# A change to a kernel

A Trainium2 kernel in raw Bass. Each change is traced through the code before it is run; then its result is given, and at the end why.

## The inputs

From the reference program:

~~~python
kernel_name = 'mk_gnn_ffn_d2_gnn_r8_707b2c'
~~~

The reference program's inputs, by name, type and shape:

~~~text
x: float32 [6250, 256]
src: int32 [206250]
dst: int32 [206250]
edge_weight: float32 [206250]
L0_gnn_W: float32 [256, 256]
L0_gnn_att_src: float32 [4, 64]
L0_gnn_att_dst: float32 [4, 64]
L0_gnn_bias: float32 [256]
L0_ffn_Wr: float32 [256, 8]
L0_ffn_br: float32 [8]
L0_ffn_ln_g: float32 [8, 256]
L0_ffn_ln_b: float32 [8, 256]
L0_ffn_W1: float32 [8, 256, 1024]
L0_ffn_b1: float32 [8, 1024]
L0_ffn_W2: float32 [8, 1024, 256]
L0_ffn_b2: float32 [8, 256]
L1_gnn_W1: float32 [256, 256]
L1_gnn_b1: float32 [256]
L1_gnn_W2: float32 [256, 256]
L1_gnn_b2: float32 [256]
L1_ffn_W_gat: float32 [256, 16]
L1_ffn_att_src: float32 [4, 4]
L1_ffn_att_dst: float32 [4, 4]
L1_ffn_b_gat: float32 [16]
L1_ffn_ln_gamma: float32 [16]
L1_ffn_ln_beta: float32 [16]
L1_ffn_W1: float32 [4, 256, 512]
L1_ffn_b1: float32 [4, 512]
L1_ffn_W2: float32 [4, 512, 256]
L1_ffn_b2: float32 [4, 256]
L1_ffn_edge_index: int32 [2, 131072]
~~~

## The kernel

This version passes the check below. Parts that the changes do not touch are left out, as marked.

~~~python
from contextlib import ExitStack
import concourse.bass as bass
from concourse import mybir
F32 = mybir.dt.float32
I32 = mybir.dt.int32
U32 = mybir.dt.uint32
ALU = mybir.AluOpType
ACT = mybir.ActivationFunctionType
AX = mybir.AxisListType
P = 128
N = 6250
D = 256
NB = -(-N // P)
NP = NB * P
# ... lines 15 to 17 left out
HEADS = 4
# ... lines 19 to 22 left out
GRP = 8
RINGS = 4
# ... lines 25 to 48 left out
    def sem(self, name):
        self.sems.append(self.layer.enter_context(self.nc.semaphore(name)))
        return self.sems[-1]
# ... lines 52 to 73 left out
class Scope:
# ... lines 75 to 83 left out
    def ps(self, name, shape, dt=F32):
        return self.ctx.enter_context(self.nc.psum_tensor(name, shape, dt))
    def block(self):
        return self.ctx.enter_context(self.nc.Block())
def at_least(eng, sem, value):
    if not isinstance(value, int) or value > 0:
        eng.wait_ge(sem, value)
# ... lines 91 to 107 left out
        self.eng, self.sem, self.n = eng, sem, 0
    def __call__(self, ins, sem=None):
# ... lines 110 to 120 left out
    sh.X = sh.sb("X", [P, NB, D])
    sh.ident = sh.sb("ident", [P, P])
    sh.iota = sh.sb("iota", [P, P])
    sh.ones = sh.sb("ones", [P, P])
    sh.tri = sh.sb("tri", [P, P])
    sh.valid = sh.sb("valid", [P, NB])
    sh.lane = sh.sb("lane", [P, 1])
    s_x, s_cst, s_pre = sh.sem("x_loaded"), sh.sem("constants"), sh.sem("memsets")
    sh.x_ready = (s_x, 7 * 16)
# ... lines 130 to 156 left out
    def __init__(self, sh, sc, tag, mean_rstd, x_ready=None):
        self.sh, self.out, self.x_ready = sh, mean_rstd, x_ready
# ... lines 159 to 181 left out
        _, _, s_sq, s_ve, _ = self.sems
# ... lines 183 to 193 left out
def project_nodes(sh, tag, stats, weight, ncols, att=None, table=None, table_cols=0, keep=None, keep_from=0,
                  stats2=None, zero=None, sort=None, count=0, clear=None, turned_rows=None,
                  fetch=None):
# ... lines 197 to 347 left out
def plan_steps(sh, first_dst, edges, planned, planned_block, stats):
    nc = sh.nc
    s = {n: sh.sem(f"plan_{n}") for n in ("first", "iota", "op", "start", "sums", "tile", "float", "turned", "out",
# ... lines 351 to 356 left out
    with Scope(nc) as sc:
# ... lines 358 to 369 left out
        RAW = sc.sb("plan_RAW", [P, NA, SCH, P], I32)
        RF = sc.sb("plan_RF", [P, 2, SCH, P])
# ... lines 372 to 387 left out
        def _(pool):
            for out, pattern, mult in ((PI, [[0, 1]], 1), (ROW, [[1, NS]], 0), (COL, [[P, SCH]], 1)):
                pool.iota(out[:, :], pattern, base=0, channel_multiplier=mult,
                          allow_small_or_imprecise_dtypes=True).then_inc(s["iota"], 1)
            pool.wait_ge(s["tile"], 1)
            for c in range(SCH):
                for a in range(NA):
                    rows = RAW[:, a, c, :] if a < 2 else RAW[:, a, c, :].bitcast(F32)
# ... lines 396 to 398 left out
        def _(v):
# ... lines 400 to 403 left out
            v.wait_ge(s["iota"], 3)
# ... lines 405 to 420 left out
            for bk in range(NBK):
# ... lines 422 to 426 left out
                for a in range(NA):
                    v.wait_ge(s["turned"], bk * NA + a + 1)
# ... lines 429 to 438 left out
        def _(pe):
# ... lines 440 to 444 left out
            for bk in range(NBK):
                for a in range(NA):
# ... lines 447 to 453 left out
                    for c in range(bk * BK, min(SCH, bk * BK + BK)):
                        rows = RF[:, a, c, :] if a < 2 else RAW[:, a, c, :].bitcast(F32)
                        m = pe.transpose(pT[n % 2][:, (c - bk * BK) * P:(c - bk * BK + 1) * P], rows, sh.ident[:, :])
                    m.then_inc(s["turned"], 1)
# ... lines 458 to 460 left out
        self.sh, self.src_t, self.dst_t, self.slots = sh, src_t, dst_t, slots
# ... lines 462 to 482 left out
        self.sh, self.tag, self.src, self.rounds0 = sh, tag, (planned_block, first_dst), rounds0
# ... lines 484 to 532 left out
def graph_pass(sh, tag, planned, planned_block, table, width, acc, acc_zeroed, gather_done, rounds0, keep=None, gmax=None,
# ... lines 534 to 544 left out
        names += ["sum", "tiles", "room"]
# ... lines 546 to 548 left out
    with Scope(nc) as sc:
# ... lines 550 to 563 left out
        G = sc.sb(f"{tag}_G", [P, RINGS, GRP, width])
        S = sc.sb(f"{tag}_S", [P, RINGS, GRP, P])
# ... lines 566 to 569 left out
        if attend:
# ... lines 571 to 574 left out
            ARG = sc.sb(f"{tag}_ARG", [P, 2, GRP, HEADS])
# ... lines 576 to 578 left out
            pF = sc.ps(f"{tag}_pF", [P, 512])
            pN = pF[:, 256:256 + P]
# ... lines 581 to 613 left out
        def gathered(eng, rnd, r):
            eng.wait_ge(gather_done[r], (rnd + rounds0 + 1) * 16 * GRP)
        def turned(k):
# ... lines 617 to 625 left out
        def _(sp):
# ... lines 627 to 633 left out
            if not attend:
                sp.dma_start(WT[:, :], planned[2]).then_inc(s["loaded"], 16)
                with sp.Fori(0, TG - AHEAD) as g:
                    sums = sp.value_load(tables.summed(g), min_val=1, max_val=2 * SG)
                    sp.wait_ge(s["sum"], sums)
                    sp.sem_inc(s["room"], 1)
        @block.gpsimd
        def _(pool):
            pool.wait_ge(s["loaded"], n_loads)
            def step_attending(k):
# ... lines 644 to 646 left out
                for u in range(GRP):
                    pool.indirect_dma_start(G[:, r, u, :], None, table, bass.IndirectOffsetOnAxis(
                        ap=IDX[:, k * GRP + u:k * GRP + u + 1].bitcast(U32), axis=0)).then_inc(gather_done[r], 16)
                    if u == HG - 1:
                        pool.wait_ge(gather_done[r], (k // RINGS + rounds0) * 16 * GRP + 16 * HG)
            def step_placing(g):
                r = g % RINGS
                at_least(pool, s["room"], g - AHEAD + 1)
                for u in range(GRP):
                    pool.indirect_dma_start(G[:, r, u, :], None, table, bass.IndirectOffsetOnAxis(
                        ap=IDX[:, g * GRP + u:g * GRP + u + 1].bitcast(U32), axis=0)).then_inc(gather_done[r], 16)
                    if u == HG - 1:
                        pool.wait_ge(gather_done[r], (g // RINGS + rounds0) * 16 * GRP + 16 * HG)
# ... lines 660 to 674 left out
        def _(v):
            v.wait_ge(s["loaded"], n_loads)
            v.wait_ge(*acc_zeroed)
            def prepare(r):
                if r == 0:
                    v.tensor_scalar(sort.PAIR[:, :, 0], SRC, N - 1, None, ALU.min).then_inc(s["prep"], 1)
                    v.tensor_scalar(TI, DST, P - 1, None, ALU.bitwise_and).then_inc(s["prep"], 1)
                    v.tensor_copy(KEY[:, :], sh.iota[:, 0:NB + 1]).then_inc(s["prep"], 1)
# ... lines 683 to 722 left out
            def onehots(rnd, r):
# ... lines 724 to 726 left out
                v.tensor_tensor(S[:, r], pN.unsqueeze(1).broadcast_to([P, GRP, P]),
                                REL[:, bass.ds(k * GRP, GRP)].unsqueeze(2).broadcast_to([P, GRP, P]),
                                ALU.is_equal).then_inc(s["onehot"], 1)
            def onehot(rnd, r, u):
# ... lines 731 to 734 left out
                v.tensor_scalar(S[:, r, u, :], sh.iota[:, :], rel, WT[:, bass.ds(k * GRP + u, 1)],
                                ALU.is_equal, ALU.mult).then_inc(s["onehot"], 1)
            def node_sums(blk):
                return acc[:, bass.ds(blk, 1), :].rearrange("p a d -> p (a d)")
            def add(k, u, blk):
# ... lines 740 to 743 left out
                v.tensor_tensor(node_sums(blk), pM[u % BANKS][:, 0:width], node_sums(blk), ALU.add).then_inc(s["added"], 1)
            def add_of_half(rnd, r, u, blk):
                k = rnd * RINGS + r
                if u % HG == 0:
                    v.wait_ge(s["sum"], k * 2 + u // HG + 1)
# ... lines 749 to 755 left out
            def step_attend(rnd, r, phase=None, b=None):
                k = rnd * RINGS + r
                par = r % 2
# ... lines 759 to 768 left out
                def product(q):
                    rows = G[:, r, 2 * q:2 * q + 2, 0:D].rearrange("p u (h q) -> p u h q", h=HEADS)
                    fac = factors(par)[:, 2 * q:2 * q + 2, :].unsqueeze(3).broadcast_to([P, 2, HEADS, D // HEADS])
                    v.tensor_tensor(rows, rows, fac, ALU.mult).then_inc(s["gp"], 1)
# ... lines 773 to 776 left out
                v.tensor_tensor(Z[:, par, 0], G[:, r, :, D:D + HEADS], pA[:, par], ALU.add).then_inc(s["z"], 1)
                v.tensor_tensor(Z[:, par, 1], gmax[:, :].unsqueeze(1).broadcast_to([P, GRP, HEADS]), pA[:, par],
                                ALU.add).then_inc(s["z"], 1)
                v.wait_ge(s["z"], k * 2 + 2)
                v.scalar_tensor_tensor(L[:, par].rearrange("p a u h -> p (a u h)"), Z[:, par].rearrange("p a u h -> p (a u h)"),
                                       SLOPE, Z[:, par].rearrange("p a u h -> p (a u h)"),
                                       ALU.mult, ALU.max).then_inc(s["lr"], 1)
                add_before(0)
                if ahead:
                    v.wait_ge(s["onehot"], k + 3)
                v.wait_ge(s["lr"], k + 1)
                v.tensor_tensor(ARG[:, par], L[:, par, 0], L[:, par, 1], ALU.subtract).then_inc(s["arg"], 1)
# ... lines 789 to 799 left out
            def step_weighted(rnd, r):
                blk = load_registers(v, regs, BLK, (rnd * RINGS + r) * GRP)
                for u in range(GRP):
                    if not last(rnd, r):
                        onehot(*after(rnd, r), u)
                    add_of_half(rnd, r, u, blk[u])
            if attend:
                v.tensor_copy(pN, sh.iota[:, :]).then_inc(s["iota"], 1)
                v.tensor_copy(p1, sh.ones[:, 0:1]).then_inc(s["iota"], 1)
                v.wait_ge(s["iota"], 2)
# ... lines 810 to 815 left out
            else:
                for u in range(GRP):
                    onehot(0, 0, u)
                over_groups(v, step_weighted)
            v.wait_ge(s["added"], NS)
        if not attend:
            @block.scalar
            def _(a):
                with a.Fori(0, SG) as k:
                    landed = [a.value_load(tables.landed(k, j), min_val=1, max_val=2 * SG * 16 * GRP) for j in range(RINGS)]
                    for done, count in zip(gather_done, landed):
                        a.wait_ge(done, count)
                    a.sem_inc(s["tiles"], 1)
        if attend:
            @block.scalar
            def _(a):
                def copy(k):
                    a.wait_ge(s["part"], turned(k))
# ... lines 834 to 840 left out
                def step(rnd, r, phase=None, b=None):
                    k = rnd * RINGS + r
                    sorting = phase in ("count", "rank") and r % 2 == 0
                    a.wait_ge(s["arg"], k + 1)
                    at_least(a, s["gp"], k * HG)
                    a.activation(factors(r % 2), ARG[:, r % 2], ACT.Exp).then_inc(s["p"], 1)
                    a.activation(G[:, r, :, D:D + HEADS], ARG[:, r % 2], ACT.Exp).then_inc(s["pcol"], 1)
# ... lines 848 to 861 left out
        def _(pe):
# ... lines 863 to 866 left out
            def transposes(k, r):
                at_least(pe, s["copied"], k)
                pe.wait_ge(s["onehot"], k + 1)
                for u in range(GRP):
                    m = pe.transpose(pT[:, u, :], S[:, r, u, :], sh.ident[:, :])
# ... lines 872 to 880 left out
            def pair_sums(k, r, pair):
                if pair == 0:
                    pe.wait_ge(s["pcol"], k + 1)
                pe.wait_ge(s["gp"], k * PAIRS + pair + 1)
                at_least(pe, s["added"], k * GRP + 2 * pair + 2 - BANKS)
                for u in (2 * pair, 2 * pair + 1):
                    m = pe.matmul(pM[u % BANKS][:, 0:width], S[:, r, u, :], G[:, r, u, :], start=True, stop=True)
# ... lines 888 to 905 left out
            def step_weighted(rnd, r):
# ... lines 907 to 909 left out
                pe.wait_ge(s["onehot"], (k + 1) * GRP)
                for half in range(2):
                    at_least(pe, s["added"], (k - 2) * GRP + (half + 1) * HG)
                    for u in range(half * HG, (half + 1) * HG):
                        rows = G[:, :, :, :].rearrange("p r u d -> p (r u) d")[:, bass.ds(at[u], 1), :]
                        m = pe.matmul(pM[r % 2 * 2 + half][:, u % HG, :], S[:, r, u, :], rows.rearrange("p a d -> p (a d)"),
                                      start=True, stop=True)
                    m.then_inc(s["sum"], 1)
# ... lines 918 to 926 left out
def table_maximum(sh, tag, keep, col, gmax):
    nc = sh.nc
    s = {n: sh.sem(f"{tag}_{n}") for n in ("max", "turned", "diag", "spread", "done")}
    with Scope(nc) as sc:
# ... lines 931 to 933 left out
        pM = sc.ps(f"{tag}_pM", [HEADS, P])
        pG = sc.ps(f"{tag}_pG", [P, HEADS])
        block = sc.block()
        @block.vector
        def _(v):
# ... lines 939 to 943 left out
            v.wait_ge(s["turned"], 1)
# ... lines 945 to 951 left out
        def _(pe):
            pe.wait_ge(s["max"], 2)
            pe.transpose(pM[:, :], M[:, :], sh.ident[:, :]).then_inc(s["turned"], 1)
            pe.wait_ge(s["diag"], 2)
            pe.matmul(pG[:, :], sh.ones[0:HEADS, :], DG[:, :], start=True, stop=True).then_inc(s["spread"], 1)
def self_factor(sh, v, a, s, keep, col, gmax, Z, PS):
    def on_vector():
        av, dv = keep[:, :, col:col + HEADS], keep[:, :, col + HEADS:col + 2 * HEADS]
        v.tensor_tensor(Z[:, 0], av, dv, ALU.add).then_inc(s, 1)
        v.tensor_tensor(Z[:, 1], gmax[:, :].unsqueeze(1).broadcast_to([P, NB, HEADS]), dv, ALU.add).then_inc(s, 1)
# ... lines 962 to 966 left out
    def on_scalar():
        a.wait_ge(s, 4)
        a.activation(PS[:, :, :], PS[:, :, :], ACT.Exp).then_inc(s, 1)
    return on_vector, on_scalar
def finish_attention(sh, tag, acc, table, keep, gmax, bias, x, sort, count):
# ... lines 972 to 977 left out
    with Scope(nc) as sc:
# ... lines 979 to 981 left out
        H = sc.sb(f"{tag}_H", [P, 2, U7, D])
# ... lines 983 to 1003 left out
        def _(v):
# ... lines 1005 to 1009 left out
            def spread(ap):
                return ap.unsqueeze(3).broadcast_to([P, U7, HEADS, D // HEADS])
# ... lines 1012 to 1015 left out
            def stage(it, n):
# ... lines 1017 to 1027 left out
                elif n == 3:
                    v.tensor_tensor(sums, sums, B[:, :].unsqueeze(1).broadcast_to([P, U7, D]), ALU.add).then_inc(s["op"], 1)
# ... lines 1030 to 1039 left out
def finish_weighted(sh, tag, acc, stats, w1t, w2t, b1, b2, sort, count):
# ... lines 1041 to 1043 left out
    with Scope(nc) as sc:
# ... lines 1045 to 1052 left out
        pO = sc.ps(f"{tag}_pO", [P, 4, 2, D])
        pT = [sc.ps(f"{tag}_pT{j}", [P, 2, KC, P]) for j in range(2)]
# ... lines 1055 to 1089 left out
        def _(pe):
            def turn(it, u):
# ... lines 1092 to 1094 left out
                for j, rows in enumerate((XR, SR)):
                    for c in range(KC):
                        m = pe.transpose(pT[u % 2][:, j, c, :], rows[:, u, c * P:(c + 1) * P], sh.ident[:, :])
# ... lines 1098 to 1113 left out
        def _(v):
# ... lines 1115 to 1130 left out
            def outputs(it):
# ... lines 1132 to 1134 left out
                v.tensor_tensor(O[:, :, :], pall, B[:, 0, :].unsqueeze(1).broadcast_to([P, U7, D]), ALU.add).then_inc(s["op"], 1)
# ... lines 1136 to 1155 left out
class DenseExperts:
    E, H = 4, 512
    HC = H // P
    def __init__(self, sh, layer, tag, w1, b1, w2, b2, ys):
        self.sh, self.src, self.ys = sh, (w1, b1, w2, b2), ys
        E, HC = self.E, self.HC
        self.XT = layer.sb(f"{tag}_XT", [P, NB, KC, P])
        self.W1 = layer.sb(f"{tag}_W1", [P, E, KC, self.H])
        self.W2 = layer.sb(f"{tag}_W2", [P, E, HC, D])
        self.B2 = layer.sb(f"{tag}_B2", [P, E, D])
        self.B1 = layer.sb(f"{tag}_B1", [E * HC, P])
        self.B1T = layer.sb(f"{tag}_B1T", [P, E * HC])
        self.GT = layer.sb(f"{tag}_GT", [P, 2, HC, P])
# ... lines 1169 to 1180 left out
    def psum(self, pH, pY):
        self.pH, self.pY = pH, pY
    def by_w1(self, pe, i, e):
        q = i * self.E + e
        n = len(self.pH)
        at_least(pe, self.s["gelu"], (q + 1 - n) * self.HC)
        for c in range(self.HC):
            for k in range(KC):
                m = pe.matmul(self.pH[e % n][:, c, :], self.W1[:, e, k, c * P:(c + 1) * P],
                              self.XT[:, bass.ds(i, 1), k, :].rearrange("p a m -> p (a m)"), start=(k == 0), stop=(k == KC - 1))
        m.then_inc(self.s["h"], 1)
    def by_w2(self, pe, i, e):
        q = i * self.E + e
        n = len(self.pY)
        at_least(pe, self.s["yc"], q + 1 - n)
        pe.wait_ge(self.s["gelu"], (q + 1) * self.HC)
        for c in range(self.HC):
            m = pe.matmul(self.pY[e % n][:, 0:D], self.GT[:, e % 2, c, :], self.W2[:, e, c, :], start=(c == 0),
                          stop=(c == self.HC - 1))
        m.then_inc(self.s["y"], 1)
    def gelu(self, a, i, e):
# ... lines 1202 to 1204 left out
        for c in range(self.HC):
            a.activation(self.GT[:, e % 2, c, :], self.pH[e % len(self.pH)][:, c, :], ACT.Gelu,
                         bias=self.B1T[:, e * self.HC + c:e * self.HC + c + 1]).then_inc(self.s["gelu"], 1)
    def add_b2(self, v, i, e):
# ... lines 1209 to 1211 left out
        v.tensor_tensor(self.Y[:, e, :], self.pY[e % len(self.pY)][:, 0:D], self.B2[:, e, :], ALU.add).then_inc(self.s["yc"], 1)
# ... lines 1213 to 1215 left out
def load_slots(sh, tag, sort, slot, offset_of, keep, ad_at, dense):
    s = {n: sh.sem(f"{tag}_{n}") for n in ("row", "op", "ge", "sums", "done", "loaded")}
    C = NTS // 4
    E = dense.E
    with Scope(sh.nc) as sc:
# ... lines 1221 to 1226 left out
        pB = sc.ps(f"{tag}_pB", [P, 4, 512])
        block = sc.block()
        @block.gpsimd
        def _(pool):
            pool.iota(ROW[:, :], [[1, NTS]], base=0, channel_multiplier=0,
# ... lines 1232 to 1240 left out
        def _(v):
            then = Chain(v, s["op"])
            v.wait_ge(dense.s["b1_turned"], 1)
            v.tensor_copy(dense.B1T[:, :], pB[:, 0, 0:E * dense.HC]).then_inc(dense.s["b1"], 1)
# ... lines 1245 to 1257 left out
        def _(pe):
            dense.wait_loaded(pe)
            n = E * dense.HC
            pe.transpose(pB[:, 0, 0:n], dense.B1[:, :], sh.ident[0:n, 0:n]).then_inc(dense.s["b1_turned"], 1)
            pe.wait_ge(dense.s["b1"], 1)
            pe.wait_ge(s["ge"], 1)
            for q in range(4):
                m = pe.matmul(pB[:, q, 0:C], sh.ones[0:NB, :], GE[:, q * C:(q + 1) * C], start=True, stop=True)
            m.then_inc(s["sums"], 1)
def slot_pass(sh, tag, sort, slot, offset_of, table, ad_at, gmax, pS_all, dense, slot_rows, gather_done, rounds0):
    nc = sh.nc
    EX = 4
    HE = HEADS * EX
    width = HE + HEADS
    STEP = 2 * RINGS
    FULL = SGF // STEP
    E = dense.E
    PAIRS = [[0], [1, 2], [3], [4, 5], [6], [7, 8], [9], [10, 11]]
    REST = [[0], [1], [2], [3], [], []]
    NPAIR = sum(len(x) for x in PAIRS)
    CH = -(-NTS // P)
    s = {n: sh.sem(f"{tag}_{n}") for n in ("iota", "onehot", "sum", "turned", "ad", "z", "lr", "arg", "p", "pcol", "gp",
                                           "zeroed", "slots_turned", "slots_copied", "slots_stored")}
    s_rows = [sh.sem(f"{tag}_rows{r}") for r in range(RINGS)]
    with Scope(nc) as sc:
        G = sc.sb(f"{tag}_G", [P, RINGS, GRP, width])
        S = sc.sb(f"{tag}_S", [P, RINGS, GRP, P])
        pairs_flat = sort.PAIR[:, :, :].rearrange("p t c -> p (t c)").bitcast(F32)
        RT = pairs_flat[:, 0:CH * P].rearrange("p (c m) -> p c m", m=P)
        ST = [x.rearrange("p (u m) -> p u m", m=P) for x in (
            sc.sb(f"{tag}_ST", [P, GRP * P])[:, :], sort.ADDR[:, :].bitcast(F32),
            pairs_flat[:, 0:GRP * P], pairs_flat[:, GRP * P:2 * GRP * P])]
        Z = sc.sb(f"{tag}_Z", [P, 2, 2, GRP, HEADS])
# ... lines 1291 to 1302 stand in the diff
                step(0, g)
            with eng.Fori(1, FULL) as it:
                for g in range(STEP):
                    step(it, g)
            for g in range(SGF - FULL * STEP):
                step(FULL, g)
        def number(it, g):
            return it * STEP + g
        def later(it, g, n):
            return it + (g + n) // STEP, (g + n) % STEP
        def exists(it, g):
            k = number(it, g)
            return not isinstance(k, int) or 0 <= k < SGF
        def round_of(it, g):
            return it * (STEP // RINGS) + g // RINGS
        def pairs(it, g):
            if not exists(it, g):
                return []
            table_of = REST if isinstance(it, int) and it == FULL else PAIRS
# ... lines 1322 to 1329 left out
        def _(sp):
            sp.wait_ge(s["slots_copied"], len(turn_in))
# ... lines 1332 to 1335 left out
            def rows(it, g):
                k, r = number(it, g), g % RINGS
                at_least(sp, s["ad"], k - RINGS + 1)
                sp.dma_start(ST[r].rearrange("p u m -> p (u m)"),
                             bcast_rows(slot_rows.rearrange("t m -> (t m)")[bass.ds(k * (GRP * P), GRP * P)])).then_inc(s_rows[r], 16)
            def step(it, g):
                for pair in pairs(*later(it, g, -2)):
                    dense.store(sp, *block_expert(*pair))
                if exists(*later(it, g, RINGS)):
                    rows(*later(it, g, RINGS))
            for g in range(RINGS):
                rows(0, g)
            over_groups(sp, step)
            for e in range(E):
                sp.wait_ge(dense.s_stored[e], NB * 16)
        @block.gpsimd
        def _(pool):
            node_of_slot = slot[:, :, :].rearrange("p t c -> p (t c)")
            for k in range(SGF):
                r = k % RINGS
                at_least(pool, s["sum"], k - RINGS + 1)
# ... lines 1357 to 1367 stand in the diff
                v.wait_ge(s["slots_turned"], j + 1)
                c0, c1 = 4 * j, min(CH, 4 * j + 4)
                n = chunk(c1 - 1)
                if n == P:
                    v.tensor_copy(RT[:, c0:c1, :], out[:, 0:(c1 - c0) * P].rearrange("p (c m) -> p c m", m=P)).then_inc(s["slots_copied"], 1)
                else:
                    v.tensor_copy(RT[0:n, c0, :], out[0:n, 0:P]).then_inc(s["slots_copied"], 1)
            v.wait_ge(s["iota"], 1)
# ... lines 1376 to 1382 stand in the diff
                r = g % RINGS
                v.wait_ge(s_rows[r], (round_of(it, g) + 1) * 16)
                v.tensor_scalar(ST[r], ST[r], sh.lane[:, 0:1], None, ALU.is_equal).then_inc(s["turned"], 1)
            def step(it, g):
                k, r, par = number(it, g), g % RINGS, g % 2
                v.wait_ge(s["ad"], k + 1)
                v.wait_ge(gather_done[r], (round_of(it, g) + rounds0[r] + 1) * 16 * GRP)
                v.tensor_tensor(Z[:, par, 0], G[:, r, :, HE:width], pA[:, par], ALU.add).then_inc(s["z"], 1)
                v.tensor_tensor(Z[:, par, 1], gmax[:, :].unsqueeze(1).broadcast_to([P, GRP, HEADS]), pA[:, par],
                                ALU.add).then_inc(s["z"], 1)
                v.wait_ge(s["z"], k * 2 + 2)
                v.scalar_tensor_tensor(L[:, par].rearrange("p a u h -> p (a u h)"), Z[:, par].rearrange("p a u h -> p (a u h)"),
                                       SLOPE, Z[:, par].rearrange("p a u h -> p (a u h)"),
                                       ALU.mult, ALU.max).then_inc(s["lr"], 1)
                v.wait_ge(s["lr"], k + 1)
                v.tensor_tensor(ARG[:, par], L[:, par, 0], L[:, par, 1], ALU.subtract).then_inc(s["arg"], 1)
                if exists(*later(it, g, 2)):
                    turned_onehots(*later(it, g, 2))
                if exists(*later(it, g, 1)):
                    onehots(*later(it, g, 1))
                for pair in pairs(*later(it, g, -2)):
                    dense.add_b2(v, *block_expert(*pair))
                v.wait_ge(s["p"], k + 1)
                rows = G[:, r, :, 0:HE].rearrange("p u (h q) -> p u h q", h=HEADS)
                v.tensor_tensor(rows, rows, pF[:, par].unsqueeze(3).broadcast_to([P, GRP, HEADS, EX]),
                                ALU.mult).then_inc(s["gp"], 1)
            turned_onehots(0, 0)
            turned_onehots(0, 1)
            onehots(0, 0)
            over_groups(v, step)
        @block.scalar
        def _(a):
            def step(it, g):
                k, r = number(it, g), g % RINGS
                a.wait_ge(s["arg"], k + 1)
                at_least(a, s["gp"], k)
                a.activation(pF[:, g % 2], ARG[:, g % 2], ACT.Exp).then_inc(s["p"], 1)
                a.activation(G[:, r, :, HE:width], ARG[:, g % 2], ACT.Exp).then_inc(s["pcol"], 1)
                for pair in pairs(it, g):
                    dense.gelu(a, *block_expert(*pair))
            over_groups(a, step)
        @block.tensor
        def _(pe):
            regs = [[pe.alloc_register(f"{tag}_p{j}_{u}") for u in range(GRP)] for j in range(2)]
            def offsets(k, j):
                pe.reg_load(regs[j], offset_of[0:1, bass.ds(k * GRP, GRP)])
                return [pe.snap(x, min_val=0, max_val=512 + (NB - 26) * width) for x in regs[j]]
            def spread(it, g):
                k, r = number(it, g), g % RINGS
                at = offsets(k, 0)
                at_least(pe, s["z"], 2 * k)
                pe.wait_ge(s["turned"], k + 1)
                for u in range(GRP):
                    nodes = ad_at[:, :, :].rearrange("p a b -> p (a b)")[:, bass.ds(at[u], HEADS)]
                    m = pe.matmul(pA[:, g % 2, u, :], ST[r][:, u, :], nodes, start=True, stop=True)
                m.then_inc(s["ad"], 1)
            def sums(it, g):
                k, r = number(it, g), g % RINGS
                at = offsets(k, 1)
                pe.wait_ge(s["onehot"], k + 1)
                pe.wait_ge(s["pcol"], k + 1)
                pe.wait_ge(s["gp"], k + 1)
                for u in range(GRP):
                    m = pe.matmul(pS_all[:, bass.ds(at[u], width)], S[:, r, u, :], G[:, r, u, :], start=False, stop=False,
                                  skip_group_check=True)
                m.then_inc(s["sum"], 1)
            def step(it, g):
                if exists(*later(it, g, 1)):
                    spread(*later(it, g, 1))
                for pair in pairs(it, g):
                    dense.by_w1(pe, *block_expert(*pair))
                    if not (isinstance(it, int) and it == 0 and pair[1] == 0):
                        dense.by_w2(pe, *block_expert(*pair_before(*pair)))
                if exists(*later(it, g, -1)):
                    sums(*later(it, g, -1))
                if isinstance(it, int) and it == FULL and REST[g] == [] and REST[g - 1] != []:
                    dense.by_w2(pe, *block_expert(FULL, REST[g - 1][0]))
            for j, out in enumerate(turn_in):
# ... lines 1461 to 1465 left out
            pe.wait_ge(s["slots_copied"], len(turn_in))
# ... lines 1467 to 1469 left out
def score_and_mix(sh, tag, pS_all, keep, gmax, b_gat, gamma, beta, ys, out):
    nc = sh.nc
    EX = 4
    HE = HEADS * EX
    RND = NB // U7
    s = {n: sh.sem(f"{tag}_{n}") for n in ("self", "par", "fin", "var", "sq", "diff", "exp", "mixed", "stored")}
    s_in = [sh.sem(f"{tag}_in{j}") for j in range(2)]
    with Scope(nc) as sc:
        ZS = sc.sb(f"{tag}_ZS", [P, 2, NB, HEADS])
        PS = sc.sb(f"{tag}_PS", [P, NB, HEADS])
        R = sc.sb(f"{tag}_R", [P, NB, HE])
        R2 = sc.sb(f"{tag}_R2", [P, NB, HE])
# ... lines 1482 to 1484 left out
        PAR = sc.sb(f"{tag}_PAR", [P, 3, HE])
        SCORES = sc.sb(f"{tag}_SCORES", [P, NB, EX])
        REV = sc.sb(f"{tag}_REV", [P, EX])
# ... lines 1488 to 1491 left out
        OH = sc.sb(f"{tag}_OH", [P, TOP, NB, EX])
        Q = sc.sb(f"{tag}_Q", [P, NB, EX])
        GATE = sc.sb(f"{tag}_GATE", [P, NB, EX])
        Y = sc.sb(f"{tag}_Y", [P, 2, EX, U7, D])
        block = sc.block()
        @block.sync
        def _(sp):
            for j, w in enumerate((b_gat, gamma, beta)):
                sp.dma_start(PAR[:, j, :], bcast_rows(w)).then_inc(s["par"], 16)
            def load(it):
                for e in range(EX):
# ... lines 1503 to 1506 left out
            for it in range(RND):
                sp.wait_ge(s["mixed"], (it + 1) * U7 * EX)
# ... lines 1509 to 1516 left out
        def _(v):
            self_factor(sh, v, None, s["self"], keep, HE, gmax, ZS, PS)[0]()
# ... lines 1519 to 1522 left out
            def all16(j):
                return PAR[:, j, :].unsqueeze(1).broadcast_to([P, NB, HE])
            def per_head(ap):
                return ap.unsqueeze(3).broadcast_to([P, NB, HEADS, EX])
            then(v.tensor_tensor(heads(R[:, :, :]), heads(keep[:, :, 0:HE]), per_head(PS[:, :, :]), ALU.mult))
            for half in range(2):
# ... lines 1529 to 1531 left out
                then(v.tensor_tensor(DN[:, b0:b0 + n, :], PS[:, b0:b0 + n, :], sums[:, :, HE:HE + HEADS], ALU.add))
                then(v.tensor_tensor(R[:, b0:b0 + n, :], R[:, b0:b0 + n, :], sums[:, :, 0:HE], ALU.add))
            then(v.reciprocal(DN[:, :, :], DN[:, :, :]))
            then(v.tensor_tensor(heads(R[:, :, :]), heads(R[:, :, :]), per_head(DN[:, :, :]), ALU.mult))
            v.wait_ge(s["par"], 48)
            then(v.tensor_tensor(R[:, :, :], R[:, :, :], all16(0), ALU.add))
            then(v.tensor_reduce(MU[:, :], R[:, :, :], AX.X, ALU.add))
            then(v.tensor_scalar(MU[:, :], MU[:, :], 1.0 / HE, None, ALU.mult))
            wide = [P, NB, HE]
            then(v.tensor_tensor(R[:, :, :], R[:, :, :], MU[:, :].unsqueeze(2).broadcast_to(wide), ALU.subtract))
            then(v.tensor_tensor(R2[:, :, :], R[:, :, :], R[:, :, :], ALU.mult))
            then(v.tensor_reduce(VR[:, :], R2[:, :, :], AX.X, ALU.add))
            then(v.tensor_scalar(VR[:, :], VR[:, :], 1.0 / HE, EPS, ALU.mult, ALU.add), s["var"])
            v.wait_ge(s["sq"], 1)
            then(v.reciprocal(VR[:, :], VR[:, :]))
            then(v.tensor_tensor(R[:, :, :], R[:, :, :], VR[:, :].unsqueeze(2).broadcast_to(wide), ALU.mult))
# ... lines 1548 to 1551 left out
            all_e = [P, NB, EX]
            def by_e(ap):
                return ap.unsqueeze(1).broadcast_to(all_e)
            def by_i(ap):
                return ap.unsqueeze(2).broadcast_to(all_e)
            then(v.tensor_scalar(REV[:, :], sh.iota[:, 0:EX], -1.0, float(EX), ALU.mult, ALU.add))
# ... lines 1558 to 1575 left out
            for it in range(RND):
                v.wait_ge(s_in[it % 2], (it // 2 + 1) * EX * 16)
                for e in range(EX):
                    for u in range(U7):
                        i = it * U7 + u
                        if e > 0:
                            v.wait_ge(s["mixed"], (it * EX + e - 1) * U7 + u + 1)
# ... lines 1583 to 1585 left out
        def _(a):
            self_factor(sh, None, a, s["self"], keep, HE, gmax, ZS, PS)[1]()
# ... lines 1588 to 1590 left out
            a.activation(DD[:, :], DD[:, :], ACT.Exp).then_inc(s["exp"], 1)
def route(sh, tag, E, logits, weights, pos, pos_get, expert_of, sort=None, count=0):
# ... lines 1593 to 1595 left out
    s = {n: sh.sem(f"{tag}_{n}") for n in ("iota", "op", "diff", "onehots", "exp", "mm")}
    with Scope(nc) as sc:
# ... lines 1598 to 1613 left out
        pW = sc.ps(f"{tag}_pW", [P, TOP, 512])
        pC = sc.ps(f"{tag}_pC", [P, TOP, 512])
        block = sc.block()
        @block.gpsimd
        def _(pool):
            pool.iota(DUMP[:, :], [[P, TOP]], base=ROWS, channel_multiplier=1,
                      allow_small_or_imprecise_dtypes=True).then_inc(s["iota"], 1)
# ... lines 1621 to 1623 left out
        def _(a):
            a.wait_ge(s["diff"], 1)
            a.activation(DD[:, :], DD[:, :], ACT.Exp).then_inc(s["exp"], 1)
# ... lines 1627 to 1635 left out
        def _(v):
            then = Chain(v, s["op"])
            all_e = [P, NB, E]
            def by_e(ap):
                return ap.unsqueeze(1).broadcast_to(all_e)
            def by_i(ap):
                return ap.unsqueeze(2).broadcast_to(all_e)
            then(v.tensor_scalar(REV[:, :], sh.iota[:, 0:E], -1.0, float(E), ALU.mult, ALU.add))
# ... lines 1644 to 1676 left out
            then(v.tensor_tensor(INC[:, :, :], INC[:, :, :], BASE[:, :].unsqueeze(1).broadcast_to([P, J, E]), ALU.add))
            then(v.tensor_tensor(INC[:, :, :], INC[:, :, :], OH[:, :, :, :].rearrange("p k i e -> p (k i) e"), ALU.mult))
            then(v.tensor_reduce(PF[:, :], INC[:, :, :], AX.X, ALU.add))
            v.wait_ge(s["iota"], 1)
# ... lines 1681 to 1685 left out
            then(v.tensor_scalar(EF[:, :], sh.iota[0:1, 0:NT], CUM[0:1, 0:1], None, ALU.is_ge))
            for e in range(1, E - 1):
                then(v.scalar_tensor_tensor(EF[:, :], sh.iota[0:1, 0:NT], CUM[0:1, e:e + 1], EF[:, :], ALU.is_ge, ALU.add))
            then(v.tensor_copy(expert_of[:, 0:NT], EF[:, :]))
def order_rows(sh, tag, E, stats, stats2, pos, node_of, rows, ew, sort=None, count=0):
# ... lines 1691 to 1696 left out
    with Scope(nc) as sc:
# ... lines 1698 to 1706 left out
        pR = sc.ps(f"{tag}_pR", [P, NT])
        ew.psum(sc)
        block = sc.block()
        @block.gpsimd
        def _(pool):
            pool.iota(NODE[:, :], [[P, NB]], base=0, channel_multiplier=1,
# ... lines 1713 to 1716 left out
        def _(sp):
            for i in range(NB):
                sp.wait_ge(s["xn"], i + 1)
                sp.dma_start(rows[i * P:(i + 1) * P, :], XR[:, i % XB, :]).then_inc(s_row[i % XB], 16)
# ... lines 1721 to 1731 left out
        def _(v):
# ... lines 1733 to 1752 left out
            def _(it):
                for k in range(TOP):
                    for u in range(U7):
                        n, i = it * COLS + k * U7 + u, it * U7 + u
                        at_least(v, s["mm"], n - U7 + 1)
                        v.tensor_scalar(OL[:, u, :], sh.iota[:, :], LO[:, k, bass.ds(i, 1)], None,
                                        ALU.is_equal).then_inc(s["lo"], 1)
                        v.tensor_scalar(MV[:, u, :], sh.iota[:, 0:NT], HI[:, k, bass.ds(i, 1)], NODE[:, bass.ds(i, 1)],
# ... lines 1761 to 1775 left out
class ExpertWeights:
    def __init__(self, sh, layer, tag, E, H, w1, b1, w2, b2, ln_g=None, ln_b=None):
        self.sh, self.tag, self.E, self.H, self.src = sh, tag, E, H, (w1, w2, b2)
        self.HC = H // P
        self.vecs = [(b1, E * self.HC)] + ([(ln_g, E * KC), (ln_b, E * KC)] if ln_g is not None else [])
        self.gain = ln_g is not None
        self.W2 = layer.sb(f"{tag}_W2", [P, E * self.HC * D])
        self.B2 = layer.sb(f"{tag}_B2", [P, E, D])
        self.VR = layer.sb(f"{tag}_VR", [P, 3, P])
        self.VT = layer.sb(f"{tag}_VT", [P, 3, E * self.HC])
        self.loaded, self.w2_loaded = (sh.sem(f"{tag}_{n}") for n in ("vectors", "w2"))
        self.turned, self.copied = (sh.sem(f"{tag}_{n}") for n in ("turned", "copied"))
    def fetch(self, sp):
        _, w2, b2 = self.src
        n2 = self.HC * D
        for j, (vec, m) in enumerate(self.vecs):
            sp.dma_start(self.VR[0:m, j, :], vec.rearrange("e (c p) -> (e c) p", p=P)).then_inc(self.loaded, 16)
        for e in range(self.E):
            sp.dma_start(self.B2[:, e, :], bcast_rows(b2[e])).then_inc(self.w2_loaded, 16)
            sp.dma_start(self.W2[:, e * n2:(e + 1) * n2].rearrange("p (c n) -> p c n", c=self.HC),
                         w2[e].rearrange("(c p) n -> p c n", p=P)).then_inc(self.w2_loaded, 16)
    def psum(self, sc):
        self.pV = sc.ps(f"{self.tag}_pV", [P, 3, P])
    def on_tensor(self, pe):
        pe.wait_ge(self.loaded, 16 * len(self.vecs))
        for j, (_, m) in enumerate(self.vecs):
            t = pe.transpose(self.pV[:, j, 0:m], self.VR[0:m, j, :], self.sh.ident[0:m, 0:m])
        t.then_inc(self.turned, 1)
    def on_vector(self, v):
        v.wait_ge(self.turned, 1)
        for j, (_, m) in enumerate(self.vecs):
            v.tensor_copy(self.VT[:, j, 0:m], self.pV[:, j, 0:m]).then_inc(self.copied, 1)
def experts(sh, tag, E, H, ew, expert_of, node_of, rows, ys, y_stored, sort=None, count=0):
    nc = sh.nc
    HC = H // P
# ... lines 1811 to 1818 left out
    with Scope(nc) as sc:
# ... lines 1820 to 1822 left out
        GT = sc.sb(f"{tag}_GT", [P, 2, HC, P])
        Y = sc.sb(f"{tag}_Y", [P, 2, D])
        pH = [sc.ps(f"{tag}_pH{j}", [P, HC, P]) for j in range(2)]
        pI = sc.ps(f"{tag}_pI", [P, KC, P])
        pY = sc.ps(f"{tag}_pY", [P, D])
# ... lines 1828 to 1840 left out
        def _(sp):
# ... lines 1842 to 1845 left out
            def step(rnd, j):
# ... lines 1847 to 1850 left out
                elif not isinstance(t, int) or t - 1 + SLOTS < NT:
                    ex, = expert(sp, regs[0:1], t - 1 + SLOTS)
                    sp.wait_ge(s["h"], t * (HC // BC))
# ... lines 1854 to 1860 left out
        def _(pool):
            for t in range(NT):
                at_least(pool, s["tin"], t - 1)
                pool.indirect_dma_start(XI[:, t % 2, :], None, rows, bass.IndirectOffsetOnAxis(
# ... lines 1865 to 1867 left out
        def _(a):
            regs = [a.alloc_register(f"{tag}_a{j}") for j in range(2)]
            def copy_in(t, b, e):
                a.wait_ge(s["tin"], t + 1)
                at_least(a, s["h"], (t - 1) * (HC // BC))
# ... lines 1873 to 1881 left out
            def step(rnd, j):
# ... lines 1883 to 1889 left out
                for c in range(HC):
                    if c % BC == 0:
                        a.wait_ge(s["h"], t * (HC // BC) + c // BC + 1)
                    a.activation(GT[:, b, c, :], pH[b][:, c, :], ACT.Gelu,
                                 bias=VT[:, 0, bass.ds(e * HC + c, 1)]).then_inc(s["gelu"], 1)
# ... lines 1895 to 1898 left out
        def _(v):
            v.wait_ge(ew.w2_loaded, 32 * E)
            regs = [v.alloc_register(f"{tag}_v")]
            def step(rnd, j):
# ... lines 1903 to 1906 left out
                v.tensor_tensor(Y[:, b, :], pY[:, :], B2[:, bass.ds(e, 1), :].rearrange("p a d -> p (a d)"),
# ... lines 1908 to 1910 left out
        def _(pe):
            regs = [pe.alloc_register(f"{tag}_p{j}") for j in range(1)]
            def turn_in(t, b, nth):
# ... lines 1914 to 1918 left out
            def by_w1(t, rnd, j):
                pe.wait_ge(s_w1[j], (rnd + 1) * KC * 16)
                pe.wait_ge(s["xt"], t + 1)
                at_least(pe, s["gelu"], (t - 1) * HC)
                for c in range(HC):
                    for k in range(KC):
                        m = pe.matmul(pH[j % 2][:, c, :], W1[:, j, k, c * P:(c + 1) * P],
# ... lines 1926 to 1928 left out
            def by_w2(t, b, e):
                at_least(pe, s["yc"], t)
                for c in range(HC):
                    pe.wait_ge(s["gelu"], t * HC + c + 1)
# ... lines 1933 to 1948 left out
def combine(sh, tag, weights, pos_get, ys, y_stored, y_counts, out=None, then=None, sort=None, scatters=0):
    nc = sh.nc
    s = {n: sh.sem(f"{tag}_{n}") for n in ("sum",)}
    s_got = [sh.lasting_sem(f"{tag}_got{j}") for j in range(2)]
    PAIRS = U7 * TOP
    with Scope(nc) as sc:
# ... lines 1955 to 1964 left out
        if then is not None:
# ... lines 1966 to 1976 left out
            def _(a):
                def root(rnd, par):
                    a.wait_ge(t["eps"], rnd * 2 + par + 1)
                    a.activation(AG[:, par, :, 1], AG[:, par, :, 1], ACT.Sqrt).then_inc(t["root"], 1)
                every_pair(a, root)
        if out is not None:
            s_o = sh.sem("out_stored")
            @block.sync
            def _(sp):
                for it in range(NB // U7):
                    sp.wait_ge(s["sum"], (it + 1) * PAIRS)
# ... lines 1988 to 1993 left out
        def _(pool):
            for sem, count in zip(y_stored, y_counts):
                pool.wait_ge(sem, count)
            for it in range(NB // U7):
                par = it % 2
                at_least(pool, s["sum"], (it - 1) * PAIRS)
                for i in range(it * U7, (it + 1) * U7):
                    for k in range(TOP):
                        pool.indirect_dma_start(R[:, par, k, i % U7, :], None, ys, bass.IndirectOffsetOnAxis(
                            ap=pos_get[:, k, i:i + 1].bitcast(U32), axis=0)).then_inc(s_got[par], 16)
# ... lines 2004 to 2008 left out
        def _(v):
            def normalise(it, par):
                at_least(v, t["ag"], it * U7)
                v.wait_ge(s["sum"], (it + 1) * PAIRS)
# ... lines 2013 to 2019 left out
                for u in range(U7):
                    v.bn_aggr(AG[:, par, u, :], ST[:, u, :]).then_inc(t["ag"], 1)
                v.wait_ge(t["ag"], (it + 1) * U7)
                v.tensor_scalar(AG[:, par, :, 1], AG[:, par, :, 1], EPS, None, ALU.add).then_inc(t["eps"], 1)
                v.wait_ge(t["root"], it + 1)
                v.reciprocal(AG[:, par, :, 1], AG[:, par, :, 1]).then_inc(t["rstd"], 1)
                v.wait_ge(t["rstd"], it + 1)
                v.tensor_copy(stats[:, bass.ds(it * U7, U7), :], AG[:, par]).then_inc(t["kept"], 1)
                for u in range(U7):
                    i = it * U7 + u
                    at_least(v, s_row[u], it * 16)
                    v.tensor_scalar(XR[:, u, :], sh.X[:, bass.ds(i, 1), :].rearrange("p a d -> p (a d)"),
                                    AG[:, par, u, 0:1], AG[:, par, u, 1:2], ALU.subtract, ALU.mult).then_inc(t["xn"], 1)
            def step(rnd, par):
                it = rnd * 2 + par
                v.wait_ge(s_got[par], (rnd + 1) * PAIRS * 16)
                for k in range(TOP):
                    for u in range(U7):
                        if k > 0:
                            v.wait_ge(s["sum"], it * PAIRS + u + 1)
                        i = it * U7 + u
                        row = sh.X[:, bass.ds(i, 1), :].rearrange("p a d -> p (a d)")
                        v.scalar_tensor_tensor(row, R[:, par, k, u, :], weights[:, k, bass.ds(i, 1)], row,
                                               ALU.mult, ALU.add).then_inc(s["sum"], 1)
# ... lines 2044 to 2051 left out
            v.wait_ge(s["sum"], NB * TOP)
def add_bias(sh, tag, L, bias, E):
    s_b, s_a = sh.sem(f"{tag}_loaded"), sh.sem(f"{tag}_added")
    with Scope(sh.nc) as sc:
# ... lines 2056 to 2061 left out
        def _(v):
            v.wait_ge(s_b, 16)
            v.tensor_tensor(L[:, :, :], L[:, :, :], B[:, :].unsqueeze(1).broadcast_to([P, NB, E]), ALU.add).then_inc(s_a, 1)
# ... lines 2065 to 2077 left out
def build(nc, a, out):
    def dram(name, shape):
        return nc.dram_tensor(name, shape, F32, kind="Internal").ap()
    with ExitStack() as ctx:
        sh = Shared(nc, ctx)
# ... lines 2083 to 2085 left out
        rows = [dram(f"rows{j}", (NP, D)) for j in range(2)]
# ... lines 2087 to 2092 left out
        gather_done = [sh.lasting_sem(f"gather_done{j}") for j in range(RINGS)]
# ... lines 2094 to 2143 left out
        with Scope(nc) as layer:
# ... lines 2145 to 2148 left out
            dense = DenseExperts(sh, edges, "ew1", a["L1_ffn_W1"], a["L1_ffn_b1"], a["L1_ffn_W2"], a["L1_ffn_b2"], ys_all)
# ... lines 2150 to 2206 left out
~~~

## The check

Each version is built for the chip and then run in the instruction-level simulator with its race detector on. The run must end, and the outputs must be finite and agree with the reference within bounds. A version can fail by a data race, a semaphore race, a deadlock, NaN or inf, wrong values, a read of memory that it has not written, or a refusal by the build. The simulator fills memory that was never written with NaN and refuses most reads of bytes that still belong to an earlier tile.

## Change 1, to the kernel above

~~~diff
--- before.py
+++ after.py
@@ -1291,12 +1291,13 @@
         L = sc.sb(f"{tag}_L", [P, 2, 2, GRP, HEADS])
         ARG = sc.sb(f"{tag}_ARG", [P, 2, GRP, HEADS])
         pA = sc.ps(f"{tag}_pA", [P, 2, GRP, HEADS])
-        pF = sc.ps(f"{tag}_pF", [P, 2, GRP, HEADS])
-        pN = sc.ps(f"{tag}_pN", [P, P])
-        pH = sc.ps(f"{tag}_pH", [P, dense.HC, P])
+        pFN = sc.ps(f"{tag}_pFN", [P, 512])
+        pF = pFN[:, 0:2 * GRP * HEADS].rearrange("p (a u h) -> p a u h", a=2, u=GRP)
+        pN = pFN[:, 256:256 + P]
+        pH = [sc.ps(f"{tag}_pH{j}", [P, dense.HC, P]) for j in range(2)]
         pY = [sc.ps(f"{tag}_pY{j}", [P, 512]) for j in range(2)]
-        dense.psum([pH], pY)
-        turn_in = [pH[:, :, :].rearrange("p c m -> p (c m)"), pY[0][:, :], pY[1][:, :]]
+        dense.psum(pH, pY)
+        turn_in = [pH[0][:, :, :].rearrange("p c m -> p (c m)"), pY[0][:, :], pY[1][:, :]]
         block = sc.block()
         def over_groups(eng, step):
             for g in range(STEP):
@@ -1357,11 +1358,9 @@
                 for u in range(GRP):
                     pool.indirect_dma_start(G[:, r, u, :], None, table, bass.IndirectOffsetOnAxis(
                         ap=node_of_slot[:, 2 * (k * GRP + u):2 * (k * GRP + u) + 1].bitcast(U32), axis=0)).then_inc(gather_done[r], 16)
-                    if u == GRP // 2 - 1:
-                        pool.wait_ge(gather_done[r], (k // RINGS + rounds0[r]) * 16 * GRP + 16 * GRP // 2)
         @block.vector
         def _(v):
-            v.tensor_copy(pN[:, :], sh.iota[:, :]).then_inc(s["iota"], 1)
+            v.tensor_copy(pN, sh.iota[:, :]).then_inc(s["iota"], 1)
             for half in range(2):
                 v.memset(pS_all[:, half * 512:(half + 1) * 512], 0.0).then_inc(s["zeroed"], 1)
             for j, out in enumerate(turn_in):
@@ -1376,7 +1375,7 @@
             def onehots(it, g):
                 k, r = number(it, g), g % RINGS
                 at_least(v, s["sum"], k - RINGS + 1)
-                v.tensor_tensor(S[:, r], pN[:, :].unsqueeze(1).broadcast_to([P, GRP, P]),
+                v.tensor_tensor(S[:, r], pN.unsqueeze(1).broadcast_to([P, GRP, P]),
                                 slot[:, bass.ds(k * GRP, GRP), 1].bitcast(F32).unsqueeze(2).broadcast_to([P, GRP, P]),
                                 ALU.is_equal).then_inc(s["onehot"], 1)
             def turned_onehots(it, g):
~~~

### Trace

1. The diff, hunk by hunk.
 - PSUM tensors: `pF` (64 fp32 columns) and `pN` (128 columns) lose their own tensors and become views of `pFN`, `[P, 512]`: `pF` is columns 0:64, `pN` columns 256:384. `pH` becomes a list of two `[P, HC, P]` tensors.
 - `dense.psum(pH, pY)` takes the list; `turn_in` uses `pH[0]`.
 - Pool loop: the mid-group wait on `gather_done[r]` after the fourth gather goes.
 - Vector: `pN[:, :]` becomes `pN` in the initial copy and in `onehots`.

2. PSUM space. Before: `pA`, `pF`, `pN`, `pH`, two `pY` took six banks, plus `pS_all`, whose two halves of 512 fp32 take two, making eight. After: `pA`, `pFN`, two `pH`, two `pY` are six, plus two, again eight. `pH` has HC = 512/128 = 4, so 4*128 fp32 = 2 KiB, one bank each. The total still fits.

3. Shapes of the views. `pFN[:, 0:2 * GRP * HEADS]` is 2*8*4 = 64 columns, split as a=2, u=8, h=4; `pF[:, g % 2]` is `[P, 8, 4]`, matching `ARG[:, g % 2]`. `pF[:, par].unsqueeze(3)` broadcasts to `[P, 8, 4, 4]`. `pN` is `[P, 128]`, and `unsqueeze(1)` gives `[P, 1, P]`. All are fp32 and accessed by Vector or Scalar, which may read and write PSUM in a 4-byte dtype. The views are legal.

4. First writes. `pN` is written by `v.tensor_copy(pN, sh.iota[:, :])`, and `v.wait_ge(s["iota"], 1)` precedes `onehots(0, 0)`. `pF[:, par]` is written by the Exp that increments `p`, and Vector reads it after `v.wait_ge(s["p"], k + 1)`. No unwritten bytes are read through either name.

5. Two `pH` banks: can `by_w1` overwrite a bank that a Gelu still reads? n = 2, so the wait is `gelu >= (q + 1 - 2) * 4`. At q = 0 and 1 there is none. At q = 2 the wait is 4: expert 0 has finished reading `pH[0]`. At q = 5 it is 16: q = 3, the previous user of `pH[1]`, is done. E = 4 is even, so e % 2 alternates through every block, and `gelu` picks `self.pH[e % len(self.pH)]`, the same bank. PE writing `pH[1]` beside Scalar reading `pH[0]` is two banks. This closes for `pH`. The guard of `GT` in `gelu` is in left-out lines; `by_w2` keeps its own waits `yc` and `gelu >= (q + 1) * HC`, unchanged.

6. `turn_in`. The transposes into `pH[0]`, `pY[0]`, `pY[1]` are copied by Vector, each copy raising `slots_copied`; PE has `pe.wait_ge(s["slots_copied"], len(turn_in))`, three, printed after the loop over `turn_in`. `pH[1]` is first touched by a matmul with `start=(k == 0)`, which overwrites. This closes.

7. Removed Pool wait: can a gather now overwrite `G[:, r]` early? Group k first does `at_least(pool, s["sum"], k - RINGS + 1)`. For k = 4 that is sum >= 1, and group 0's sums follow `gp`, which follows Vector's wait `(0 + rounds0 + 1) * 128` on `gather_done[0]`. So the previous eight gathers of a ring have all landed before its next eight are issued, and every printed remaining reader waits for the full 128 per round. The intermediate value 64 is no longer waited on. In-flight gathers rise to at most 4*8 = 32, or 32*128 = 4096 row transfers. The Trainium skill warns that too many descriptors for the Pool carveout can hang but gives no count for this form. No printed line shows that limit being met.

8. Shared bank of `pF` and `pN`: who accesses it, and when? Scalar writes `pF` in step k: `a.wait_ge(s["arg"], k + 1)`, `at_least(a, s["gp"], k)`, then Exp into `pF[:, g % 2]`. Vector reads `pN` in `onehots` for k + 1 and reads `pF` in the `gp` multiply. Scalar's other Exp writes `G` in SBUF.

9. `pF` against `pF`. Scalar's write for k + 1 needs gp >= k + 1, so Vector's read of `pF` in step k is over. Vector's read in step k waits p >= k + 1, and the following write is held by that same gp. Ordered.

10. `pF` write against `pN` read. Vector's order in step k: ARG with `.then_inc(s["arg"], 1)`, then `turned_onehots(k+2)`, then `onehots(k+1)`, then `v.wait_ge(s["p"], k + 1)`. Take k = 0: ARG completes and arg = 1; Scalar needs arg >= 1 and gp >= 0, so its Exp into `pFN` columns 0:32 may start. Vector meanwhile goes to `turned_onehots(0, 2)` and `onehots(0, 1)`, which reads `pFN` columns 256:384 on all partitions. Does any wait order the two? `onehots` waits only `sum >= k + 1 - 3`, which for k = 0 is none, and in general concerns group k - 3. `turned_onehots` waits `s_rows`, a DMA count. The wait on `p` comes after `onehots`. Scalar waits neither `onehot` nor anything later than `arg`.

11. Could another chain order them? PE's `sums(k)` needs `pcol` and `gp` of k, so any sum that would imply Exp k is later than what `onehots(k+1)` waits for. In a middle trip, k = 20: `onehots(21)` waits sum >= 18, groups 0 to 17; Exp 20 starts from arg >= 21 and gp >= 20. Both are free together. Near the end, k = SGF - 2: `turned_onehots` of k + 2 does not exist, so `onehots` directly follows ARG, exactly when Scalar is released. At k = SGF - 1 there is no next `onehots`.

12. Is a shared bank with disjoint columns a conflict? The Trainium skill's PSUM page says that ScalarE write with VectorE read on one bank and quadrant raises `PSUM_COLLISION` even at disjoint columns, and that semaphores must guard by bank and quadrant. Both cover all 128 partitions, so all quadrants coincide. Before the change `pF` and `pN` were separate tensors in separate banks, so this order was harmless.

13. Comparison with `graph_pass`, which uses the same packing, `pN = pF[:, 256:256 + P]`. There, in `step_attend`, `if ahead: v.wait_ge(s["onehot"], k + 3)` stands before the ARG instruction that raises `arg`; the one-hot read of the bank is finished before Scalar is let in. `slot_pass` has neither that wait nor that order: its `onehots` is issued after ARG.

14. Weighing. Space, shapes, the two `pH` banks and the removed Pool wait close on printed lines, apart from the unquantified descriptor load. The unordered pair, Scalar's Exp into `pF` and Vector's read of `pN` in `onehots` of the next group, exists from the first group on and recurs in every step that has a successor. The forecast is a PSUM bank conflict reported as a data race in `slot_pass`.

Verdict before the run: it fails with a data race (chance of passing: 8 in 100).

### Result

The version failed with a data race.

~~~text
PsumBankConflict: PSUM bank conflict (core 0): Activation WRITE(q_pFN) and the earlier DVE READ(q_pFN) both use PSUM bank 3, partitions 0-31, and nothing orders them: the earlier instruction is DVE instruction #8744 and engine Activation is only synchronized with DVE instructions through #8742.
Prior Instruction I-34925 : DVE TensorTensor out=[dt.float32@q_S_set+1024:[[4096, 128], [1, 1024]]] in=[dt.float32@q_pFN_set+256:[[512, 128], [0, 8], [1, 128]], dt.float32@slot_set+17:[[2144, 128], [2, 8], [0, 128]]] op=AluOpType.is_equal  update:S[q_onehot]++1
Current Instruction I-35530 : ACT Activation wait:S[q_arg]>=1 out=[dt.float32@q_pFN_set:[[512, 128], [1, 32]]] in=[dt.float32@q_ARG_set:[[64, 128], [1, 32]], 0, 1, 0] func=ActivationFunctionType.Exp  update:S[q_p]++1
~~~

## Trying a fix

Step 10 found this: DVE #8744 is the `q_onehot` read of `q_pFN` columns 256 on; Activation's Exp into columns 0:32 is synchronized through #8742 only. Scalar must wait for the next group's `onehot` before Exp, which keeps the shared bank and Vector's order.

~~~diff
--- before.py
+++ after.py
@@ -1416,4 +1416,6 @@
                 a.wait_ge(s["arg"], k + 1)
                 at_least(a, s["gp"], k)
+                if exists(*later(it, g, 1)):
+                    a.wait_ge(s["onehot"], k + 2)
                 a.activation(pF[:, g % 2], ARG[:, g % 2], ACT.Exp).then_inc(s["p"], 1)
                 a.activation(G[:, r, :, HE:width], ARG[:, g % 2], ACT.Exp).then_inc(s["pcol"], 1)
~~~

Before Exp k, `onehot` at k + 2 proves that the reads for groups 0 to k + 1 are over; group k + 2's read follows Vector's wait on `p` for group k + 1. No cycle appears: `onehots(k+1)` needs only sums through group k - 3 and stands before the wait on `p`. The last group needs no added wait. The main risk is the descriptor load after the removed Pool wait, with hidden `gelu` guards a smaller one; both look acceptable. Chance of passing: 86 in 100.

The patched version passed the check.

The run confirms that the wait orders the pair; the patched version was not run on a chip. It cures the fault and gives up the overlap of the Exp, and of Scalar's later work, with that one-hot. "Scalar must wait" is too strong: `graph_pass` orders its bank on Vector. The sentence on group k + 2's read names the wrong wait: `onehots(k+2)` stands in step k + 1 before that step's wait on `p`, and what holds it behind Exp k is the wait of step k, `v.wait_ge(s["p"], k + 1)`. The search for a cycle also has to take in `turned_onehots(k+2)`, which stands before `onehots(k+1)` and waits on `s_rows`. No printed place needs the same mending.

## Why change 1 failed

The rule is the PSUM page's: order accesses by two engines by bank and quadrant, disjoint columns included. Before the change `pF` and `pN` were separate tensors; their bank numbers are not printed, but that version passed the same check with this order, so they lay in separate banks.

A chip would be harmed if the two overlap: the page gives an error status and mostly wrong data in the read, while a write colliding only with a read landed intact, so here it is Vector's one-hot that is at risk.

The trace in hindsight. Steps 10 and 12 decided it and hold; step 13 found the contrasting wait in `graph_pass`. Recounted: 2*8*4 = 64 columns for `pF`; `pH[0]` reused at q = 2 waits gelu >= 4; the ring's 128 per round; 4*8 gathers of 128 rows make 4096. Step 2's eight banks rest on the two-bank size of `pS_all`, inferred from its memsets, and on one bank for each small tensor, which no printed line states. Step 5 leaves the `GT` guard to left-out lines. Step 7's doubt about gathers in flight is settled for the simulator only: the patched version also lacks the Pool wait and passes, while the descriptor load on a chip stays open.

To carry over. When two PSUM tensors are packed into one bank, check every pair of accesses by different engines that share a quadrant, across both views and with disjoint columns included, and find the wait or chain of waits that orders each pair; here the semaphore releasing Scalar was raised before Vector's read of the other view.
